# A change to a kernel

A Trainium2 kernel in raw Bass. Each change is traced through the code before it is run; then its result is given, and at the end why.

## The kernel

This version passes the check below. Parts that the changes do not touch are left out, as marked.

~~~python
from contextlib import ExitStack, contextmanager
import numpy as np
import concourse.bass as bass
from concourse import mybir
F32 = mybir.dt.float32
BF16 = mybir.dt.bfloat16
U32 = mybir.dt.uint32
ALU = mybir.AluOpType
ACT = mybir.ActivationFunctionType
AX = mybir.AxisListType
B, T, C = 4, 1024, 128
P = 128
NT = T // P
HALF = 512
NH, DH = 16, 8
GH = 4
# ... lines 17 to 110 left out
def constants():
# ... lines 112 to 123 left out
    parts += [("local_qk", np.where((k2 > q) | (q - k2 > 64), -BIG, 0.0)),
              ("shift", (k == q + 1) * 1.0), ("carry", ((q == P - 1) & (k == 0)) * 1.0), ("tri", (q <= k) * 1.0), ("ones", np.ones((P, P))),
# ... lines 126 to 137 left out
class Net:
# ... lines 139 to 145 left out
    def phase(self, kind, names):
        self.n += 1
        sems, mem = ExitStack(), ExitStack()
        S = {n: sems.enter_context(self.nc.semaphore(f"{kind}_{n}_{self.n}")) for n in names}
        self.stale, before = self.stale_next, self.sems_before
# ... lines 151 to 154 left out
        if before is not None:
# ... lines 156 to 162 left out
    def psum(self, name, shape, dt=F32):
        return self.mem.enter_context(self.nc.psum_tensor(f"{name}_{self.n}", shape, dt))
# ... lines 165 to 167 left out
def weave(*streams):
    heads = [[next(s, None), s] for s in streams]
    while True:
        left = [h for h in heads if h[0] is not None]
        if not left:
# ... lines 173 to 178 stand in the diff
        @block.sync
        def _(sp):
            for dst, src in net.loads:
                sp.dma_start(dst, src).then_inc(S["landed"], 16)
            sp.wait_ge(S["landed"], 16 * len(net.loads))
        @block.vector
        def _(dve):
            dve.wait_ge(S["landed"], 16 * len(net.loads))
            for dst, src in net.casts:
                nc.vector.tensor_copy(dst, src).then_inc(S["done"], 1)
            nc.vector.memset(net.count[:, :], 0.0).then_inc(S["done"], 1)
def layer_norm(net, src, dst_tok=None, dst_ch=None, gamma=None, beta=None, load=None, settle=None):
    nc = net.nc
    with net.phase("ln", ["landed", "stat", "var", "std", "rstd", "norm", "turned"]) as (S, blk):
        st = net.tmp("st", [P, NT, 6])
        mv = net.tmp("mv", [P, NT, 2])
        std = net.tmp("std", [P, NT])
# ... lines 196 to 201 stand in the diff
            @block.sync
            def _(sp):
                net.clear_previous(sp)
                if settle is not None:
                    sp.wait_ge(net.early[settle], 16 * PIECES)
                if load is not None:
                    sp.dma_start(src[:, :, :], load).then_inc(S["landed"], 16)
            @block.vector
            def _(dve):
                if load is not None:
# ... lines 212 to 226 left out
            def _(act):
                act.wait_ge(S["var"], NT + 1)
                nc.scalar.activation(std[:, :], std[:, :], ACT.Sqrt).then_inc(S["std"], 1)
                if dst_ch is not None:
                    for i in range(2):
                        act.wait_ge(S["turned"], i + 1)
                        if gamma is None:
                            nc.scalar.activation(dst_ch[:, i * HALF:(i + 1) * HALF], turn[:, i, :], ACT.Identity)
                        else:
                            nc.scalar.activation(dst_ch[:, i * HALF:(i + 1) * HALF], turn[:, i, :], ACT.Identity,
# ... lines 237 to 242 stand in the diff
                        last = nc.tensor.transpose(turn[:, t // 4, t % 4 * P:(t % 4 + 1) * P], out[:, t, :], net.ident)
                        if t % 4 == 3:
                            last.then_inc(S["turned"], 1)
@contextmanager
def attention_memory(net):
    with ExitStack() as keep:
        def kept(name, shape, dt=F32):
            return keep.enter_context(net.nc.sbuf_tensor(f"{name}_{net.n}", shape, dt))
        net.qs = [kept(f"qs{i}", [P, 2, GH, HALF], BF16) for i in range(2)]
        net.ks = [kept(f"ks{i}", [P, GH, T], BF16) for i in range(2)]
        net.prob = kept("prob", [P, PROBS, GH, HALF])
        net.vst = kept("vst", [P, 2, NT, GH, 32])
        net.mhalf = kept("mhalf", [P, 2, GH, 4, 2])
        net.mrow = kept("mrow", [P, 2, GH * 4])
        net.neg = kept("neg", [GH * 4, 2, 3, P], BF16)
        net.nrest = kept("nrest", [GH * 4, P])
        net.osb = kept("osb", [P, 2, HALF])
        net.rec = kept("rec", [P, 4, GH])
        net.small = kept("ffn_small", [P, SMALL])
# ... lines 262 to 264 left out
def load_stack(net, sp, g, landed):
    for r in range(3):
        for i in range(2):
            sp.dma_start(net.qs[g % 2][24 * r:24 * r + 24, i, :, :],
                         net.q_scr[GH * g:GH * g + GH, :, :, i * HALF:(i + 1) * HALF].rearrange("h a d t -> (a d) h t")).then_inc(landed, 16)
        sp.dma_start(net.ks[g % 2][24 * r:24 * r + 24, :, :],
                     net.k_scr[GH * g:GH * g + GH, r:r + 3].rearrange("h a d t -> (a d) h t")).then_inc(landed, 16)
STACKED = 16 * (6 + 3)
class Projection:
    names = ["product", "s", "value", "sum", "p1", "r1", "p2", "p3", "vmm", "vout", "ones", "k_first", "q_first", "first", "second", "k_others", "ones1"]
    def __init__(self, net, src_ch, w, bias=None, bias_s=None, rope=False):
        self.net, self.src_ch, self.w, self.bias, self.bias_s, self.rope = net, src_ch, w, bias, bias_s, rope
        self.units = [(m, c) for m in (1, 0) for c in range(2)]
        self.land = 17.0 if rope else 12.0
        flat = net.prob[:, :, :, :].rearrange("p b h c -> p (b h c)")
        self.part = [net.qs[1][:, :, :, :].rearrange("p i h c -> p (i h c)")[:, 0:3 * T].rearrange("p (a t) -> p a t", a=3),
# ... lines 281 to 285 left out
        self.S, self.pa, self.pb, self.pv = S, pa, pb, pv
    def tensor(self, pe):
        nc, S, w = self.net.nc, self.S, self.w
        for u, (m, c) in enumerate(self.units):
            yield 0.2 + 1.8 * u
            x = self.src_ch[:, c * HALF:(c + 1) * HALF]
            if u >= 2:
                pe.wait_ge(S["value"], u - 1)
# ... lines 294 to 296 left out
            last.then_inc(S["product"], 1)
        for t in range(NT):
# ... lines 299 to 302 left out
            if t % 4 == 3:
                last.then_inc(S["vmm"], 1)
    def vector(self, dve):
        net, nc, S, bias, bias_s = self.net, self.net.nc, self.S, self.bias, self.bias_s
        ta, tb, rest = self.ta, self.tb, self.rest
        for u, (m, c) in enumerate(self.units):
            cs = slice(c * HALF, (c + 1) * HALF)
            yield 2.0 + 1.9 * u
            dve.wait_ge(S["product"], u + 1)
            if self.rope:
                bq = 0.0 if bias is None else bias["qk"[m]]
                bs = 0.0 if bias_s is None else bias_s["qk"[m]]
                if u >= 2:
                    dve.wait_ge(S["sum"], u - 1)
                nc.vector.scalar_tensor_tensor(out=tb[:, u % 2, :], in0=self.pb[u % 2], scalar=bs, in1=net.rope_sin[:, cs],
                                               op0=ALU.add, op1=ALU.mult).then_inc(S["s"], 1)
                nc.vector.scalar_tensor_tensor(out=rest[:, u, :], in0=self.pa[u % 2], scalar=bq, in1=net.rope_cos[:, cs],
                                               op0=ALU.add, op1=ALU.mult).then_inc(S["value"], 1)
                dve.wait_ge(S["s"], u + 1)
                dve.wait_ge(S["value"], u + 1)
                nc.vector.tensor_tensor(ta[:, u, :], rest[:, u, :], tb[:, u % 2, :], ALU.add).then_inc(S["sum"], 1)
            else:
                nc.vector.tensor_scalar(ta[:, u, :], self.pa[u % 2], bias["qk"[m]], None, ALU.add).then_inc(S["value"], 1)
        for i in range(2):
            yield 10.5 + i
            dve.wait_ge(S["vmm"], i + 1)
            dst = net.v_tok[:, 4 * i:4 * i + 4, :]
            src = self.pv[i].rearrange("p (t c) -> p t c", t=4)
            if bias is None:
                nc.vector.tensor_copy(dst, src).then_inc(S["vout"], 1)
            else:
                nc.vector.tensor_tensor(dst, src, bias["v"].unsqueeze(1).broadcast_to([P, 4, C]), ALU.add).then_inc(S["vout"], 1)
    def scalar(self, act):
        nc, S, part = self.net.nc, self.S, self.part
        steps = sorted([(3.5 + 1.9 * u, 0, u) for u in range(4)] + [(6.3 + 1.9 * u, 1, u) for u in range(4)])
        for at, a, u in steps:
# ... lines 339 to 341 left out
            if a == 0:
                act.wait_ge(S["sum" if self.rope else "value"], u + 1)
                nc.scalar.activation(part[m][:, 0, cs], self.ta[:, u, :], ACT.Copy).then_inc(S["p1"], 1)
            else:
                act.wait_ge(S["r1"], u + 1)
                nc.scalar.activation(part[m][:, 1, cs], self.rest[:, u, :], ACT.Copy).then_inc(S["p2"], 1)
    def gpsimd(self, pool):
        net, nc, S, part = self.net, self.net.nc, self.S, self.part
        yield -1.0
        nc.gpsimd.memset(net.ks[0][64:96, :, :].bitcast(U32), 0x3F803F80).then_inc(S["ones"], 1)
        pool.wait_ge(S["ones"], 1)
        steps = sorted([(4.7 + 1.9 * u, 0, u) for u in range(4)] + [(7.4 + 1.9 * u, 1, u) for u in range(4)])
        for at, a, u in steps:
# ... lines 355 to 357 left out
            if a == 0:
                pool.wait_ge(S["p1"], u + 1)
                nc.gpsimd.tensor_tensor(self.rest[:, u, :], self.ta[:, u, :], part[m][:, 0, cs], ALU.subtract).then_inc(S["r1"], 1)
            else:
                pool.wait_ge(S["p2"], u + 1)
                nc.gpsimd.tensor_tensor(part[m][:, 2, cs], self.rest[:, u, :], part[m][:, 1, cs], ALU.subtract).then_inc(S["p3"], 1)
        yield self.land + 6.0
        pool.wait_ge(S["k_others"], 16 * 5)
        pool.wait_ge(S["v_ready"], 2)
        nc.gpsimd.memset(net.ks[1][64:96, :, :].bitcast(U32), 0x3F803F80).then_inc(S["ones1"], 1)
        pool.wait_ge(S["ones1"], 1)
    def transfers(self, sp):
        net, S, part = self.net, self.S, self.part
        ks, qs = net.ks[0], net.qs[0]
        first, others = slice(0, GH * DH), slice(GH * DH, C)
        yield -1.0
        sp.wait_ge(S["p3"], 2)
        for a in range(5):
            sp.dma_start(net.k_scr[0:GH, a], part[1][first, a % 3, :]).then_inc(S["k_first"], 16)
        sp.wait_ge(S["ones"], 1)
        sp.wait_ge(S["k_first"], 16 * 5)
        for r in range(3):
            sp.dma_start(ks[24 * r:24 * r + 24, :, :],
                         net.k_scr[0:GH, r:r + 3].rearrange("h a d t -> (a d) h t")).then_inc(S["first"], 16)
        for i in range(2):
            cs = slice(i * HALF, (i + 1) * HALF)
            sp.wait_ge(S["p3"], 3 + i)
            for a in range(3):
                sp.dma_start(net.q_scr[0:GH, a, :, cs], part[0][first, a, cs]).then_inc(S["q_first"], 16)
            sp.wait_ge(S["q_first"], 48 * (i + 1))
            for r in range(3):
                sp.dma_start(qs[24 * r:24 * r + 24, i, :, :],
                             net.q_scr[0:GH, :, :, cs].rearrange("h a d t -> (a d) h t")).then_inc(S[("first", "second")[i]], 16)
        for a in range(5):
            sp.dma_start(net.k_scr[GH:NH, a], part[1][others, a % 3, :]).then_inc(S["k_others"], 16)
        for a in range(3):
            sp.dma_start(net.q_scr[GH:NH, a], part[0][others, a, :]).then_inc(S["stored"], 16)
        sp.wait_ge(S["stored"], 16 * 3)
        sp.wait_ge(S["ones1"], 1)
        load_stack(net, sp, 1, S["stack1"])
class Clock:
    def __init__(self, marks):
        self.marks = marks
    def at(self, y):
        return y + sum(n for m, n in self.marks if m <= y)
    def inside(self, i, share):
        return self.marks[i][0] + sum(n for _, n in self.marks[:i]) + 0.99 * share * self.marks[i][1]
NEG = 5.0
def attention_layer(net, mode, scale, proj, ffn):
# ... lines 407 to 456 left out
        _, kt, q0, q1 = blocks[b]
# ... lines 458 to 512 left out
    for i, (_, kind, e, _) in enumerate(side):
# ... lines 514 to 517 left out
    with net.phase("att", names + proj.names + ffn.names) as (S, blk):
        net.stale_next = net.stale_next + ffn.used_up
        qs, ks, prob, vst, mhalf, mrow, neg, nrest, osb, rec = (net.qs, net.ks, net.prob, net.vst, net.mhalf, net.mrow, net.neg,
                                                                net.nrest, net.osb, net.rec)
        ps_st = net.psum("ps_st", [P, 3, HALF])
        ps_o = net.psum("ps_o", [P, HALF])
        mx = net.psum("mx", [P, 2, HALF])
        ffn.bank = net.psum("ff", [P, 2, HALF])
        proj.start(S, [ps_st[:, 0, :], ps_st[:, 1, :]], [mx[:, 0, :], mx[:, 1, :]], [ps_st[:, 2, :], ps_o[:, :]])
        ffn.start(S, clock)
        ffn.calm = [clock.at(y) + 0.8 for y in begin[:NB]]
# ... lines 529 to 531 left out
        def transfers(sp):
            yield -2.0
            net.clear_previous(sp)
            for e, (g, hf) in enumerate(batches):
# ... lines 536 to 543 left out
                if hf == 0 and 1 <= g and g + 1 < NG:
                    yield clock.at(begin[e]) + 0.6
                    sp.wait_ge(S["scores"], GH * (closes[e - 1] + 1))
                    load_stack(net, sp, g + 1, stack[(g + 1) % 2])
            sp.wait_ge(S["neg_landed"], 48 * NB)
        def scores(pe):
            def values(b):
# ... lines 551 to 556 left out
                pe.wait_ge(S["exped"], GH * (b + 1))
                for a, z in pieces[b]:
                    for h in range(GH):
# ... lines 560 to 562 left out
            for b, (e, kt, q0, q1) in enumerate(blocks):
                g, hf = batches[e]
                for h in range(GH):
                    u = GH * b + h
# ... lines 567 to 569 left out
                    if u == 0:
                        pe.wait_ge(S["value"], 4)
                        pe.wait_ge(S["vout"], 2)
# ... lines 573 to 575 left out
                    last = nc.tensor.matmul(ps_st[:, u % 3, 0:q1 - q0], ks[g % 2][0:KR, h, kt * P:(kt + 1) * P],
                                            qs[g % 2][0:KR, hf, h, q0 - hf * HALF:q1 - hf * HALF], start=True, stop=not masks)
                    for j, (m, a, z, c0, c1) in enumerate(masks):
                        last = nc.tensor.matmul(ps_st[:, u % 3, c0:c1], net.ident_bf, m[:, a:z], start=False, stop=(j == len(masks) - 1))
                    last.then_inc(S["scores"], 1)
                    if h == 3 and b >= 1:
                        yield values_at(b - 1)
# ... lines 583 to 588 stand in the diff
                yield at
                if i >= 2:
                    pe.wait_ge(S["mx_used"], i - 1)
                elif proj.rope:
                    pe.wait_ge(S["s"], 3 + i)
                bank = mx[:, i % 2, :]
                if kind == "fill":
                    t, k0, k1, h0, heads, _ = fills[e][n]
                    w = k1 - k0
                    if hf == 0 and n == 0:
                        if g == 0:
                            pe.wait_ge(S["first"], 16 * 6)
                            pe.wait_ge(S["vmm"], 2)
                        else:
                            pe.wait_ge(stack[g % 2], stacked(g))
                    if e == 1 and n == 0:
                        pe.wait_ge(S["second"], 16 * 3)
                    masks = max_masks(t, k0, k1)
                    for j in range(heads):
                        last = nc.tensor.matmul(bank[:, j * w:(j + 1) * w], qs[g % 2][0:R, hf, h0 + j, (t - 4 * hf) * P:(t - 4 * hf + 1) * P],
                                                ks[g % 2][0:R, h0 + j, k0:k1], start=True, stop=not masks)
                        for k, (m, a, z, c0, c1) in enumerate(masks):
                            last = nc.tensor.matmul(bank[:, j * w + c0:j * w + c1], net.ident_bf, m[:, a:z], start=False,
                                                    stop=(k == len(masks) - 1))
                    last.then_inc(S["mx_full"], 1)
                elif kind == "max":
                    pe.wait_ge(S["combined"], e + 1)
                    nc.tensor.transpose(bank[0:GH * 4, 0:P], mrow[:, hf, :], net.ident).then_inc(S["mx_full"], 1)
# ... lines 617 to 621 left out
        def exponentials(act):
            for b, (e, kt, q0, q1) in enumerate(blocks):
                for h in range(GH):
                    u = GH * b + h
                    yield score_at(b, h)
                    act.wait_ge(S["scores"], u + 1)
                    if u == 0:
                        act.wait_ge(S["p3"], 4)
                    if h == 0 and b >= PROBS:
                        act.wait_ge(S["summed"], b - PROBS + 1)
                    nc.scalar.activation(prob[:, b % PROBS, h, 0:q1 - q0], ps_st[:, u % 3, 0:q1 - q0], ACT.Exp,
# ... lines 633 to 642 left out
        def reductions(dve):
# ... lines 644 to 647 left out
            for i, (at, kind, e, n) in enumerate(side):
# ... lines 649 to 659 left out
                elif kind == "max":
# ... lines 661 to 664 left out
                    m = bank[0:GH * 4, 0:P]
# ... lines 666 to 678 left out
                else:
                    dve.wait_ge(S["mx_full"], i + 1)
                    dve.wait_ge(S["mx_used"], i)
                    o = bank.rearrange("p (t h c) -> p t h c", t=4, h=GH)
# ... lines 683 to 685 left out
                    dst = net.ctx_tok[:, 4 * hf:4 * hf + 4, g * GH * DH:(g + 1) * GH * DH].rearrange("p t (h d) -> p t h d", h=GH)
                    nc.vector.tensor_tensor(dst, o[:, :, :, 0:DH], rec[:, :, :].unsqueeze(3).broadcast_to([P, 4, GH, DH]),
                                            ALU.mult).then_inc(S["mx_used"], 1)
        def stationary_values(pool):
            yield max(proj.land, 14.0)
            pool.wait_ge(S["p3"], 4)
# ... lines 692 to 695 left out
            for g in range(NG):
                yield clock.at(begin[2 * g - 2] + 3.0) if g >= 2 else max(proj.land, 14.0) + 1.0
                if g == 0:
                    pool.wait_ge(S["vout"], 2)
                if g >= 2:
                    pool.wait_ge(S["summed"], closes[2 * g - 3] + 1)
                nc.gpsimd.tensor_copy(vst[:, g % 2, :, :, 0:DH],
                                      net.v_tok[:, :, g * GH * DH:(g + 1) * GH * DH].rearrange(
                                          "p t (h d) -> p t h d", h=GH)).then_inc(S["v_ready"], 1)
        with blk as block:
            @block.sync
            def _(sp):
# ... lines 708 to 714 stand in the diff
            @block.vector
            def _(dve):
                weave(reductions(dve), proj.vector(dve), ffn.vector(dve))
            @block.gpsimd
            def _(pool):
                weave(stationary_values(pool), proj.gpsimd(pool), ffn.gpsimd(pool))
def linear_tok(net, src_tok, w, dst_tok, bias=None, plus=None):
    nc = net.nc
    with net.phase("lin", ["turned", "ch", "product", "added"]) as (S, blk):
        turn = net.psum("turn", [P, 2, HALF])
        out = net.psum("out", [P, 2, HALF])
        ch = net.tmp("ch", [P, T])
        with blk as block:
            @block.sync
            def _(sp):
                net.clear_previous(sp)
            @block.tensor
            def _(pe):
                for i in range(2):
                    for j in range(4):
                        last = nc.tensor.transpose(turn[:, i, j * P:(j + 1) * P], src_tok[:, 4 * i + j, :], net.ident)
                    last.then_inc(S["turned"], 1)
                for i in range(2):
                    pe.wait_ge(S["ch"], i + 1)
                    for j in range(4):
                        t = 4 * i + j
                        last = nc.tensor.matmul(out[:, i, j * C:(j + 1) * C], ch[:, t * P:(t + 1) * P], w, start=True, stop=True)
                    last.then_inc(S["product"], 1)
            @block.scalar
            def _(act):
                for i in range(2):
                    act.wait_ge(S["turned"], i + 1)
                    nc.scalar.activation(ch[:, i * HALF:(i + 1) * HALF], turn[:, i, :], ACT.Copy).then_inc(S["ch"], 1)
            @block.vector
            def _(dve):
                for i in range(2):
                    dve.wait_ge(S["product"], i + 1)
                    d = dst_tok[:, 4 * i:4 * i + 4, :]
                    o = out[:, i, :].rearrange("p (t c) -> p t c", t=4)
                    if bias is None:
                        nc.vector.tensor_copy(d, o).then_inc(S["added"], 1)
                    else:
                        nc.vector.tensor_tensor(d, o, bias.unsqueeze(1).broadcast_to([P, 4, C]), ALU.add).then_inc(S["added"], 1)
                if plus is not None:
                    dve.wait_ge(S["added"], 2)
                    nc.vector.tensor_tensor(dst_tok[:, :, :], dst_tok[:, :, :], plus[:, :, :], ALU.add).then_inc(S["added"], 1)
def gate_update(net, g_tok):
# ... lines 762 to 768 stand in the diff
            @block.scalar
            def _(act):
                for i in range(2):
                    nc.scalar.activation(act_g[:, 4 * i:4 * i + 4, :], g_tok[:, 4 * i:4 * i + 4, :], ACT.Silu).then_inc(S["silu"], 1)
            @block.vector
            def _(dve):
                for i in range(2):
                    ts = slice(4 * i, 4 * i + 4)
                    dve.wait_ge(S["silu"], i + 1)
                    nc.vector.tensor_tensor(act_g[:, ts, :], act_g[:, ts, :], net.s_tok[:, ts, :], ALU.mult).then_inc(S["product"], 1)
                    dve.wait_ge(S["product"], i + 1)
                    nc.vector.tensor_tensor(net.x_tok[:, ts, :], net.x_tok[:, ts, :], act_g[:, ts, :], ALU.add).then_inc(S["sum"], 1)
# ... lines 781 to 784 left out
        self.net, self.out_tok, self.used_up = net, out_tok, []
# ... lines 786 to 792 left out
        self.S = S
    def transfers(self, sp):
        net, S = self.net, self.S
# ... lines 796 to 805 left out
        net, nc, S, W = self.net, self.net.nc, self.S, self.net.W
# ... lines 807 to 829 left out
        nc, S = self.net.nc, self.S
# ... lines 831 to 839 left out
        nc, S, W = self.net.nc, self.S, self.net.W
# ... lines 841 to 874 left out
class Router:
# ... lines 876 to 882 left out
        net, S, E = self.net, self.S, self.E
# ... lines 884 to 889 left out
        S = self.S
        yield 2.0
        act.wait_ge(S["ff_soft"], 3)
        self.net.nc.scalar.activation(self.lg, self.lg, ACT.Exp, scale=1.0 / temp).then_inc(S["ff_exp"], 1)
    def route_vector(self, dve, gate_b):
        net, nc, S, E = self.net, self.net.nc, self.S, self.E
# ... lines 896 to 899 left out
        nc.vector.tensor_tensor(lg, self.bank[:, 0, 0:NT * E].rearrange("p (t e) -> p t e", e=E),
                                gate_b.unsqueeze(1).broadcast_to([P, NT, E]), ALU.add).then_inc(S["ff_soft"], 1)
# ... lines 902 to 933 left out
        self.net, self.out_tok = net, out_tok
# ... lines 935 to 949 left out
        self.S, self.clock = S, clock
# ... lines 951 to 955 left out
        net, S = self.net, self.S
# ... lines 957 to 963 left out
        net, nc, S, E = self.net, self.net.nc, self.S, self.E
# ... lines 965 to 1005 left out
        nc, S = self.net.nc, self.S
# ... lines 1007 to 1018 left out
        net, nc, S, W, E = self.net, self.net.nc, self.S, self.net.W, self.E
# ... lines 1020 to 1063 left out
def relu_ffn(net):
# ... lines 1065 to 1067 left out
    with net.phase("relu_ffn", ["hid", "act", "outp", "biased", "sum"]) as (S, blk):
# ... lines 1069 to 1071 left out
        with blk as block:
            @block.sync
            def _(sp):
                net.clear_previous(sp)
            @block.tensor
            def _(pe):
                for u, (c, j) in enumerate(units):
                    if u >= 4:
                        pe.wait_ge(S["act"], u - 3)
                    nc.tensor.matmul(ph[:, u % 4, :], W("l2_w1")[:, j * P:(j + 1) * P], net.in_ch[:, c * HALF:(c + 1) * HALF],
                                     start=True, stop=True).then_inc(S["hid"], 1)
                for c in range(2):
                    pe.wait_ge(S["act"], FB * (c + 1))
                    for t in range(4 * c, 4 * c + 4):
                        for j in range(FB):
                            last = nc.tensor.matmul(po[:, c, t % 4 * C:(t % 4 + 1) * C], h[:, j, t * P:(t + 1) * P],
                                                    W("l2_w2", FB, j), start=(j == 0), stop=(j == FB - 1))
                    last.then_inc(S["outp"], 1)
            @block.scalar
            def _(act):
                for u, (c, j) in enumerate(units):
                    act.wait_ge(S["hid"], u + 1)
                    nc.scalar.activation(h[:, j, c * HALF:(c + 1) * HALF], ph[:, u % 4, :], ACT.Relu,
                                         bias=W("l2_b1", FB, j)).then_inc(S["act"], 1)
            @block.vector
            def _(dve):
                nc.vector.tensor_tensor(net.s_tok[:, :, :], net.s_tok[:, :, :], W("l2_b2").unsqueeze(1).broadcast_to([P, NT, C]),
                                        ALU.add).then_inc(S["biased"], 1)
                dve.wait_ge(S["biased"], 1)
                for c in range(2):
                    ts = slice(4 * c, 4 * c + 4)
                    dve.wait_ge(S["outp"], c + 1)
                    nc.vector.tensor_tensor(net.s_tok[:, ts, :], po[:, c, :].rearrange("p (t c) -> p t c", t=4),
                                            net.s_tok[:, ts, :], ALU.add).then_inc(S["sum"], 1)
class SwitchFfn(Router):
# ... lines 1107 to 1112 left out
        self.net, self.out_tok = net, out_tok
# ... lines 1114 to 1137 left out
        self.S, self.clock = S, clock
# ... lines 1139 to 1145 left out
        net, S = self.net, self.S
# ... lines 1147 to 1153 left out
        net, nc, S, E, CAP = self.net, self.net.nc, self.S, self.E, self.CAP
# ... lines 1155 to 1172 left out
    def vector(self, dve):
        net, nc, S, E, CAP = self.net, self.net.nc, self.S, self.E, self.CAP
# ... lines 1175 to 1178 left out
        nc.vector.tensor_tensor(mask, net.K("iota8").unsqueeze(1).broadcast_to([P, NT, E]),
                                net.top_i[:, :, 0:1].broadcast_to([P, NT, E]), ALU.is_equal).then_inc(S["ff_mask"], 1)
# ... lines 1181 to 1225 left out
        nc, S, CAP, FB = self.net.nc, self.S, self.CAP, self.FB
# ... lines 1227 to 1237 left out
    def tensor(self, pe):
        net, nc, S, W, E, CAP, FB = self.net, self.net.nc, self.S, self.net.W, self.E, self.CAP, self.FB
# ... lines 1240 to 1245 left out
        nc.tensor.matmul(self.bank[:, 0, tot:2 * tot], net.K("ones"), masks, start=True, stop=True).then_inc(S["ff_cum"], 1)
# ... lines 1247 to 1298 left out
def mamba(net, tables):
# ... lines 1300 to 1303 left out
    with ExitStack() as keep:
# ... lines 1305 to 1314 left out
        with net.phase("m_proj", ["zero", "pre", "padded", "conv", "silu", "turned", "tok", "zmm", "z", "dtmm", "step", "exp", "ln", "nega"]) as (S, blk):
# ... lines 1316 to 1320 left out
            v = net.tmp("v", [P, NT, H])
            na = net.tmp("na", [P, H])
            pp = net.psum("pp", [P, 2, HALF])
# ... lines 1324 to 1329 stand in the diff
                m = blocks[j][1]
                act.wait_ge(S["conv"], 4 * (j + 1))
                nc.scalar.activation(dest[j], acc[0:m, j % 2, :], ACT.Silu).then_inc(S["silu"], 1)
# ... lines 1333 to 1339 left out
            with blk as block:
                @block.sync
                def _(sp):
                    net.clear_previous(sp)
                @block.gpsimd
                def _(pool):
                    nc.gpsimd.memset(xp[:, :, 0:3], 0.0).then_inc(S["zero"], 1)
                @block.tensor
                def _(pe):
# ... lines 1349 to 1367 left out
                    for k, (j, i) in enumerate(turns):
                        m = blocks[j][1]
                        pe.wait_ge(S["silu"], j + 1)
                        if k >= 2:
                            pe.wait_ge(S["tok"], k - 1)
                        for q in range(4):
# ... lines 1374 to 1379 stand in the diff
                    nc.scalar.activation(e[:, :, :], e[:, :, :], ACT.Exp, scale=-1.0).then_inc(S["exp"], 1)
                    nc.scalar.activation(na[:, :], W("l3_alog"), ACT.Exp).then_inc(S["nega"], 1)
                    act.wait_ge(S["step"], 3)
# ... lines 1383 to 1398 left out
                def _(dve):
                    dve.wait_ge(S["dtmm"], 1)
                    nc.vector.tensor_tensor(u[:, :, :], pdt[:, :, :], W("l3_dtb").unsqueeze(1).broadcast_to([P, NT, H]), ALU.add).then_inc(S["step"], 1)
# ... lines 1402 to 1420 left out
                    step(nc.vector.scalar_tensor_tensor(out=da[:, :, :], in0=dt[:, :, :], scalar=-1.0,
                                                        in1=na[:, :].unsqueeze(1).broadcast_to([P, NT, H]), op0=ALU.mult, op1=ALU.mult))
# ... lines 1423 to 1435 left out
        with net.phase("m_decay", ["cums", "step", "exp", "state0"]) as (S, blk):
# ... lines 1437 to 1439 left out
            wend = kept("m_wend", [P, NT, H])
            xdt = kept("m_xdt", [P, NT, DI])
            xw = kept("m_xw", [P, NT, DI])
# ... lines 1443 to 1448 stand in the diff
                    net.clear_previous(sp)
                @block.tensor
                def _(pe):
# ... lines 1452 to 1457 stand in the diff
                    p_tot = pcum[:, NT * H:2 * NT * H].rearrange("p (t h) -> p t h", h=H)
                    wide = lambda a: a[:, :, :].rearrange("p t h -> p (t h)").unsqueeze(2).broadcast_to([P, NT * H, D])
                    heads = lambda a: a[:, :, :].rearrange("p t (h d) -> p (t h) d", h=H)
# ... lines 1461 to 1471 left out
                def _(act):
                    act.wait_ge(S["step"], 3)
                    nc.scalar.activation(ecum[:, :, :], cum[:, :, :], ACT.Exp).then_inc(S["exp"], 1)
                    nc.scalar.activation(wend[:, :, :], wend[:, :, :], ACT.Exp).then_inc(S["exp"], 1)
                    nc.scalar.activation(etot[:, :, :], etot[:, :, :], ACT.Exp).then_inc(S["exp"], 1)
        with net.phase("m_scan", ["skip", "skipped", "gated", "sq", "rows", "diff", "decay", "gmm", "mt", "intra", "inter", "smm", "scaled", "state", "part", "y"]) as (S, blk):
# ... lines 1478 to 1482 left out
            pr = net.psum("pr", [P, 2, H, P])
            pg = net.psum("pg", [P, 2, HALF])
            py = net.psum("py", [P, 2, HALF])
            pn = net.psum("pn", [P, 2, HALF])
            with blk as block:
                @block.sync
                def _(sp):
                    net.clear_previous(sp)
                @block.gpsimd
                def _(pool):
                    for t in range(NT):
                        nc.gpsimd.tensor_tensor(x_tok[:, t, :].rearrange("p (h d) -> p h d", h=H), x_tok[:, t, :].rearrange("p (h d) -> p h d", h=H),
                                                W("l3_dv").unsqueeze(2).broadcast_to([P, H, D]), ALU.mult).then_inc(S["skip"], 1)
                        pool.wait_ge(S["skip"], t + 1)
                        pool.wait_ge(S["y"], t + 1)
                        nc.gpsimd.tensor_tensor(y_tok[:, t, :], y_tok[:, t, :], x_tok[:, t, :], ALU.add).then_inc(S["skipped"], 1)
                        pool.wait_ge(S["skipped"], t + 1)
                        nc.gpsimd.tensor_tensor(y_tok[:, t, :], y_tok[:, t, :], z_tok[:, t, :], ALU.mult).then_inc(S["gated"], 1)
                    pool.wait_ge(S["gated"], NT)
# ... lines 1502 to 1532 left out
                def _(act):
                    def squares(t):
                        act.wait_ge(S["gated"], t + 1)
                        if t >= 2:
                            act.wait_ge(S["sq"], t - 1)
                        nc.scalar.activation(junk[:, t % 2, :], y_tok[:, t, :], ACT.Square, accum_out=ss[:, t:t + 1]).then_inc(S["sq"], 1)
                    for t in range(NT):
                        act.wait_ge(S["diff"], t + 1)
                        nc.scalar.activation(ex[:, t % 2, :, :], ex[:, t % 2, :, :], ACT.Exp).then_inc(S["decay"], 1)
                        if t >= 3:
                            squares(t - 3)
                    for t in range(NT - 3, NT):
                        squares(t)
# ... lines 1546 to 1589 left out
                def _(sp):
                    net.clear_previous(sp)
                    sp.dma_start(net.tabs[:, :, :], tables).then_inc(S["tabs"], 16)
                    sp.wait_ge(S["tabs"], 16)
# ... lines 1594 to 1611 left out
                def _(act):
                    act.wait_ge(S["step"], 1)
                    nc.scalar.activation(ss[:, :], ss[:, :], ACT.Sqrt).then_inc(S["std"], 1)
                    for k in range(4):
                        act.wait_ge(S["turned"], k + 1)
                        nc.scalar.activation(ych[:, k % 2, k // 2 * HALF:(k // 2 + 1) * HALF], pt[:, k, :], ACT.Copy).then_inc(S["ch"], 1)
# ... lines 1618 to 1639 left out
            def _(sp):
                net.clear_previous(sp)
            @block.tensor
            def _(pe):
                for t in range(NT):
                    last = nc.tensor.matmul(ps[:, t, :], net.K("shift"), src[:, t, HC:C], start=True, stop=(t == 0))
                    if t > 0:
                        last = nc.tensor.matmul(ps[:, t, :], net.K("carry"), src[:, t - 1, HC:C], start=False, stop=True)
                last.then_inc(S["mm"], 1)
            @block.scalar
            def _(act):
                nc.scalar.activation(dst[:, :, 0:HC], src[:, :, 0:HC], ACT.Copy).then_inc(S["low"], 1)
            @block.vector
            def _(dve):
                dve.wait_ge(S["mm"], 1)
                nc.vector.tensor_copy(dst[:, :, HC:C], ps[:, :, :]).then_inc(S["high"], 1)
def local_block(net, d):
# ... lines 1657 to 1662 left out
    with ExitStack() as keep:
# ... lines 1664 to 1669 left out
        with net.phase("l_qkv", ["turned", "first", "ch_lo", "ch_hi", "qkmm", "vmm", "sq", "v", "sums", "kstd", "qstd", "prod", "rot", "clamp",
# ... lines 1671 to 1685 left out
            with blk as block:
# ... lines 1687 to 1702 left out
                def _(pe):
# ... lines 1704 to 1729 left out
                    pe.wait_ge(S["first"], 1)
                    for n, (m, g, i) in enumerate(pairs):
# ... lines 1732 to 1747 left out
                        nc.tensor.matmul(pv[:, n % 2, :], ch[:, n * P:(n + 1) * P], W(f"l3_wqkv{d}")[:, 2 * IN:3 * IN], start=True,
                                         stop=True).then_inc(S["vmm"], 1)
# ... lines 1750 to 1756 left out
                def _(act):
# ... lines 1758 to 1766 left out
                    for n in range(NT):
# ... lines 1768 to 1774 left out
                        act.wait_ge(S["vmm"], n + 1)
# ... lines 1776 to 1779 left out
                def _(dve):
# ... lines 1781 to 1793 left out
                    nc.vector.memset(ch[high, 0:1], 0.0).then_inc(S["first"], 1)
# ... lines 1795 to 1821 left out
                def _(pool):
                    for n in range(NT):
                        for s in range(2):
                            pool.wait_ge(S["prod"], 4 * n + s + 3)
                            nc.gpsimd.tensor_tensor(o[:, n % 4, s, :], o[:, n % 4, s, :], x[:, n % 2, s, :],
                                                    (ALU.subtract, ALU.add)[s]).then_inc(S["rot"], 1)
        with net.phase("l_att", ["zero", "s", "raw", "max", "exp", "exped", "tp", "copied", "o", "inv", "norm"]) as (S, blk):
# ... lines 1829 to 1840 left out
            def normalise(dve, t):
# ... lines 1842 to 1847 left out
                nc.vector.tensor_tensor(o_tok[:, t, :].rearrange("p (h d) -> p h d", h=H), po[:, t % 2, :].rearrange("p (h d) -> p h d", h=H),
                                        inv[:, :].unsqueeze(2).broadcast_to([P, H, D]), ALU.mult).then_inc(S["norm"], 1)
            with blk as block:
                @block.sync
                def _(sp):
                    net.clear_previous(sp)
                @block.tensor
                def _(pe):
                    def scores(u):
# ... lines 1857 to 1880 left out
                    def weigh(w):
# ... lines 1882 to 1886 left out
                        first = 1 if t == 0 else 0
# ... lines 1888 to 1904 left out
                def _(act):
                    for u, (t, g) in enumerate(units):
                        lo = lows(t)
                        act.wait_ge(S["max"], u + 1)
                        if u >= 2:
                            act.wait_ge(S["tp"], 2 * (u - 1))
                        if g == 0 and t >= 2:
                            act.wait_ge(S["inv"], t - 1)
                        for i in range(4):
                            c = at(i)
                            nc.scalar.activation(pr[:, u % 2, c, lo:2 * P], ps[:, u % 2, c, lo:2 * P], ACT.Exp, bias=nm[:, u % 2, c:c + 1],
                                                 scale=rq[:, t * H + 4 * g + c:t * H + 4 * g + c + 1],
                                                 accum_out=den[:, t % 2, 4 * g + i:4 * g + i + 1]).then_inc(S["exped"], 1)
                @block.vector
                def _(dve):
                    def maxima(u):
                        t, g = units[u]
                        dve.wait_ge(S["s"], u + 1)
                        if u >= 2:
                            dve.wait_ge(S["exped"], 4 * (u - 1))
                        nc.vector.tensor_reduce(nm[:, u % 2, :], ps[:, u % 2, :, lows(t):2 * P], AX.X, ALU.max, negate=True).then_inc(S["raw"], 1)
                        dve.wait_ge(S["raw"], u + 1)
                        nc.vector.tensor_tensor(nm[:, u % 2, :], nm[:, u % 2, :], rq[:, t * H + 4 * g:t * H + 4 * g + 4], ALU.mult).then_inc(S["max"], 1)
# ... lines 1928 to 1941 left out
        with net.phase("l_wo", ["turned", "ch", "mm", "sum"]) as (S, blk):
# ... lines 1943 to 1945 left out
            with blk as block:
                @block.sync
                def _(sp):
                    net.clear_previous(sp)
                @block.tensor
                def _(pe):
# ... lines 1952 to 1958 left out
                    for t in range(NT):
# ... lines 1960 to 1962 left out
                        if t >= 2:
                            pe.wait_ge(S["sum"], t - 1)
# ... lines 1965 to 1969 left out
                def _(act):
                    for t in range(NT):
                        act.wait_ge(S["turned"], t + 1)
                        if t >= 2:
                            act.wait_ge(S["mm"], t - 1)
                        nc.scalar.activation(och[:, t % 2, :], pt[:, t % 2, :], ACT.Copy).then_inc(S["ch"], 1)
                @block.vector
                def _(dve):
                    for t in range(NT):
                        dve.wait_ge(S["mm"], t + 1)
                        nc.vector.tensor_tensor(net.xn_tok[:, t, :], po[:, t % 2, 0:C], net.xn_tok[:, t, :], ALU.add).then_inc(S["sum"], 1)
    shift_tokens(net, net.xn_tok, net.ctx_tok)
    layer_norm(net, net.ctx_tok, None, net.in_ch, gamma=W(f"l3_lg{d}"), beta=W(f"l3_lb{d}"))
    units = [(c, j) for c in range(2) for j in range(3)]
    with net.phase("l_ffn", ["mm", "gelu", "hid", "outp", "biased", "sum"]) as (S, blk):
# ... lines 1985 to 1989 left out
        with blk as block:
            @block.sync
            def _(sp):
                net.clear_previous(sp)
# ... lines 1994 to 2010 left out
            def _(act):
                for u, (c, j) in enumerate(units):
                    c0, m = hb[j]
                    act.wait_ge(S["mm"], u + 1)
                    if u >= 2:
                        act.wait_ge(S["hid"], u - 1)
                    nc.scalar.activation(gg[0:m, u % 2, :], pg[0:m, u % 2, :], ACT.Gelu, bias=W(f"l3_b1g{d}", 3, j)[0:m, :]).then_inc(S["gelu"], 1)
            @block.vector
            def _(dve):
# ... lines 2020 to 2028 left out
                for c in range(2):
                    dve.wait_ge(S["outp"], c + 1)
                    nc.vector.tensor_tensor(net.xn_tok[:, 4 * c:4 * c + 4, :], po[:, c, :].rearrange("p (t c) -> p t c", t=4),
                                            net.xn_tok[:, 4 * c:4 * c + 4, :], ALU.add).then_inc(S["sum"], 1)
LAYERS = 4
def build(nc, x, out, packs, streams, consts, const_where, local):
    ctx = ExitStack()
    with ctx:
        net = Net(nc, ctx)
        resident = [net.sbuf(f"w{i}", [P, p.shape[1]]) for i, (p, _) in enumerate(packs)]
        net.streams = streams
        net.stream = net.sbuf("stream", [P, max(p.shape[1] for p, _ in streams)])
# ... lines 2041 to 2052 left out
        net.W, net.K = W, K
        net.loads = [(table[:, :], consts)] + [(b[:, :], p) for b, (p, _) in zip(resident, packs)]
        net.ident, net.rope_cos, net.rope_sin = K("ident"), K("rope_cos"), K("rope_sin")
        net.casts = []
# ... lines 2057 to 2061 left out
        net.ident_bf = exact_bf16("ident")
        net.later_qk, net.later_kq = exact_bf16("later_qk"), exact_bf16("later_kq")
        net.band_qk, net.band_kq = exact_bf16("band_qk"), exact_bf16("band_kq")
        net.local_qk = exact_bf16("local_qk")
        net.x_tok = net.sbuf("x_tok", [P, NT, C])
        net.xn_tok = net.sbuf("xn_tok", [P, NT, C])
        net.s_tok = net.sbuf("s_tok", [P, NT, C])
        net.g_tok = net.sbuf("g_tok", [P, NT, C])
        net.ctx_tok = net.sbuf("ctx_tok", [P, NT, C])
        net.v_tok = net.sbuf("v_tok", [P, NT, C])
        net.top = net.sbuf("top", [P, NT, 8])
        net.top_i = net.sbuf("top_i", [P, NT, 8])
        net.count = net.sbuf("count", [P, 8])
        net.xn_ch = net.sbuf("xn_ch", [P, T])
        net.in_ch = net.sbuf("in_ch", [P, T])
        net.q_scr = nc.dram_tensor("q_scr", [NH, 3, DH, T], BF16, kind="Internal").ap()
        net.k_scr = nc.dram_tensor("k_scr", [NH, 5, DH, T], BF16, kind="Internal").ap()
        net.y_scr = nc.dram_tensor("y_scr", [T, C], F32, kind="Internal").ap()
        load_constants(net)
        root = DH ** -0.5
        with nc.Fori(0, B) as b:
            rows = x[b].rearrange("(t p) c -> p t c", p=P)
            layer_norm(net, net.x_tok, None, net.xn_ch, load=rows)
            with attention_memory(net):
                proj = Projection(net, net.xn_ch, {k: W("l0_w" + k) for k in ("q", "qs", "k", "ks", "v")}, rope=True)
# ... lines 2087 to 2089 left out
            if LAYERS >= 2:
                layer_norm(net, net.x_tok, None, net.xn_ch)
                with attention_memory(net):
                    proj = Projection(net, net.xn_ch, {k: W("l1_w" + k) for k in ("q", "k", "v")},
# ... lines 2094 to 2097 left out
            if LAYERS >= 3:
                layer_norm(net, net.x_tok, net.xn_tok, net.xn_ch)
                layer_norm(net, net.xn_tok, None, net.in_ch, gamma=W("l2_g1"), beta=W("l2_be1"))
                with attention_memory(net):
                    proj = Projection(net, net.in_ch, {k: W("l2_w" + k) for k in ("q", "qs", "k", "ks", "v")},
# ... lines 2103 to 2120 left out
        def _(sp):
            net.clear_previous(sp)
            sp.dma_start(dst, net.x_tok[:, :, :]).then_inc(S["written"], 16)
            sp.wait_ge(S["written"], 16)
    with net.phase("end", []) as (S, blk), blk as block:
        @block.sync
        def _(sp):
            net.clear_previous(sp)
    net.end_of_row()
def kernel(**inputs):
# ... lines 2131 to 2134 left out
    def feed(name, a):
        arrays[name] = np.ascontiguousarray(a)
        return nc.dram_tensor(name, arrays[name].shape, mybir.dt.from_np(arrays[name].dtype), kind="ExternalInput").ap()
# ... lines 2138 to 2153 left out
~~~

## The check

Each version is built for the chip and then run in the instruction-level simulator with its race detector on. The run must end, and the outputs must be finite and agree with the reference within bounds. A version can fail by a data race, a semaphore race, a deadlock, NaN or inf, wrong values, a read of memory that it has not written, or a refusal by the build. The simulator fills memory that was never written with NaN and refuses most reads of bytes that still belong to an earlier tile.

## Change 1, to the kernel above

~~~diff
--- before.py
+++ after.py
@@ -173,6 +173,9 @@
             return
         first = min(left, key=lambda h: h[0])
         first[0] = next(first[1], None)
+def keep_clock(net, bank, n):
+    for _ in range(n):
+        net.nc.tensor.matmul(bank, net.ident_bf, net.ident_bf.unsqueeze(1).broadcast_to([P, 4, P]), start=True, stop=True)
 def load_constants(net):
     nc = net.nc
     with net.phase("load", ["landed", "done"]) as (S, blk), blk as block:
@@ -196,6 +199,7 @@
         rstd = net.tmp("rstd", [P, NT])
         out = net.tmp("nrm", [P, NT, C]) if dst_tok is None else dst_tok
         turn = net.psum("turn", [P, 2, HALF])
+        spare = net.psum("spare", [P, HALF])
         if settle is not None:
             net.stale_next = net.stale_next + [net.early[settle]]
         with blk as block:
@@ -237,6 +241,7 @@
                                                  scale=gamma, bias=beta)
             @block.tensor
             def _(pe):
+                keep_clock(net, spare[:, :], 8 if load is None else 16)
                 if dst_ch is not None:
                     for t in range(NT):
                         pe.wait_ge(S["norm"], t + 1)
@@ -583,6 +588,11 @@
                         values(b - 1)
             yield values_at(len(blocks) - 1)
             values(len(blocks) - 1)
+        def warming(pe):
+            yield proj.land - 0.5
+            pe.wait_ge(S["value"], 4)
+            pe.wait_ge(S["first"], 48)
+            keep_clock(net, ps_st[:, 0, :], 14)
         def maxima(pe):
             for i, (at, kind, e, n) in enumerate(side):
                 g, hf = batches[e]
@@ -708,7 +718,7 @@
                 weave(transfers(sp), proj.transfers(sp), ffn.transfers(sp))
             @block.tensor
             def _(pe):
-                weave(scores(pe), maxima(pe), proj.tensor(pe), ffn.tensor(pe))
+                weave(scores(pe), warming(pe), maxima(pe), proj.tensor(pe), ffn.tensor(pe))
             @block.scalar
             def _(act):
                 weave(exponentials(act), proj.scalar(act), ffn.scalar(act))
@@ -762,7 +772,11 @@
     nc = net.nc
     with net.phase("gate", ["silu", "product", "sum"]) as (S, blk):
         act_g = net.tmp("act_g", [P, NT, C])
+        spare = net.psum("spare", [P, HALF])
         with blk as block:
+            @block.tensor
+            def _(pe):
+                keep_clock(net, spare[:, :], 12)
             @block.sync
             def _(sp):
                 net.clear_previous(sp)
@@ -1324,6 +1338,7 @@
             pt = net.psum("pt", [P, 2, HALF])
             pz = net.psum("pz", [P, 2, HALF])
             pdt = net.psum("pdt", [P, NT, H])
+            spare = net.psum("spare", [P, HALF])
             dest = [xs[:, 0, :], xs[:, 1, :], b_ch[:, :], c_ch[:, :]]
             turns = [(j, i) for j in range(3) for i in range(2)]
             def silu(act, j):
@@ -1374,6 +1389,7 @@
                             last = nc.tensor.transpose(pt[:, k % 2, q * m:(q + 1) * m], dest[j][:, (4 * i + q) * P:(4 * i + q + 1) * P],
                                                        net.ident[0:m, 0:m])
                         last.then_inc(S["turned"], 1)
+                    keep_clock(net, spare[:, :], 12)
                 @block.scalar
                 def _(act):
                     act.wait_ge(S["step"], 2)
@@ -1443,6 +1459,7 @@
             state = kept("m_state", [N, 2, DI])
             ss = kept("m_ss", [P, NT])
             pcum = net.psum("pcum", [P, HALF])
+            spare = net.psum("spare", [P, HALF])
             with blk as block:
                 @block.sync
                 def _(sp):
@@ -1452,6 +1469,7 @@
                     flat = da[:, :, :].rearrange("p t h -> p (t h)")
                     nc.tensor.matmul(pcum[:, 0:NT * H], net.K("tri"), flat, start=True, stop=True)
                     nc.tensor.matmul(pcum[:, NT * H:2 * NT * H], net.K("ones"), flat, start=True, stop=True).then_inc(S["cums"], 1)
+                    keep_clock(net, spare[:, :], 12)
                 @block.vector
                 def _(dve):
                     p_cum = pcum[:, 0:NT * H].rearrange("p (t h) -> p t h", h=H)
~~~

### Trace

1. The hunks, in order.
   - `keep_clock(net, bank, n)`: n TensorE matmuls, stationary `net.ident_bf`, moving a [P, 4, P] broadcast of it, into `bank`. No increment.
   - `layer_norm`: new PSUM tensor `spare` [P, 512], then 8 or 16 such matmuls at the head of the tensor block.
   - `attention_layer`: new stream `warming`, with waits on `value` >= 4 and `first` >= 48, then 14 matmuls into `ps_st[:, 0, :]`.
   - The tensor `weave` gains `warming(pe)` in second place.
   - `gate_update`: `spare`, and a new tensor block with 12 matmuls.
   - `m_proj`: `spare`, and 12 matmuls after the last transposes.
   - `m_decay`: `spare`, and 12 matmuls after the two cumulative products.

2. Operands of `keep_clock`. The stationary operand is [128, 128] BF16. The moving operand is 4 * 128 = 512 columns, with a zero step on the middle dim. The output is 512 fp32 = 2048 bytes, exactly one bank, within the 512-column limit. Both inputs start at partition 0 in SBUF, the output is PSUM, and `start=True` overwrites. The moving view is 3-D and the output 2-D, but element counts per partition match. The bytes of `ident_bf` come from `exact_bf16("ident")`, whose body is left out; `net.casts` is executed in `load_constants` before the row loop, and existing mask matmuls read the same name. Values are finite.

3. PSUM space. `layer_norm`: `turn` 2 banks + `spare` 1 = 3. `gate`: no PSUM tensor is printed besides `spare`, 1. `m_proj`: `pp` 2, `pt` 2, `pz` 2, `pdt` NT * H fp32; H is not printed, but `pcum` [P, 512] in the next phase holds 2 * NT * H values, so NT * H <= 256 and `pdt` fits in one bank. With `spare` the total is 8 of 8. `m_decay`: 1 + 1 = 2. The attention phase allocates nothing new: 3 + 1 + 2 + 2 = 8. No bank is short.

4. Is `spare` in conflict with another engine? It occupies its own bank in each phase and nothing reads it, so no same-phase reader can collide. Across phases the bank may have been read by the previous phase's VectorE. In `linear_tok` the first PE instructions also write `turn` with no wait, so the phase boundary has to order previous readers for that write too. The body of `phase` is partly left out; nothing printed shows an opening. In `m_proj` the added matmuls follow `last.then_inc(S["turned"], 1)` on the same queue, so no producer is held before its increment. In `m_decay` they follow `S["cums"]` likewise.

5. `warming` and bank `ps_st[:, 0, :]`. `proj.start` gives `pa` = `ps_st` banks 0 and 1. The projection units are u = 0..3, with `self.pa[u % 2]` read by VectorE at u = 0 and 2 for bank 0. Each `pa` read increments `value` on completion, in both the rope and the plain branch. `pe.wait_ge(S["value"], 4)` therefore covers every `pa` read. `pv` lies in `ps_st[:, 2, :]` and `ps_o`, which is untouched.

6. Could a real score in bank 0 be overwritten? `warming` sits at `proj.land - 0.5`: 16.5 with rope, 11.5 without. Score u = 0 writes `ps_st[:, 0, ...]` at a time set by `begin[0]`, which is left out. If it is later than `land - 0.5`, the fillers are issued first, and the Trainium skill states that matmuls start and complete in program order. The score matmul with `start=True` then overwrites. ScalarE waits for `scores` >= 1 before reading. The printed lines show no fault here, though the timing constant itself is unseen.

7. Could `warming` deadlock? `value` = 4 needs products 1 to 4, issued by the projection at 0.2, 2.0, 3.8 and 5.6, all before 11.5. `first` = 48 needs SP past `p3` >= 2, `ones` >= 1 and `k_first` >= 80. `p3` depends on ScalarE and GpSimd work for u = 0 and 1, whose inputs are those products. Nothing on that chain needs a later PE instruction. There is no cycle.

8. What increments `first`? SP issues three loads into `ks` rows 0..71, each `.then_inc(S["first"], 16)`. Then, for i = 0, it issues three loads into `qs[..., 0, ...]`, which use `S[("first", "second")[i]]`, again `first`, 16 each. The total is 96. The existing PE wait is `pe.wait_ge(S["first"], 16 * 6)`, the full sum. The new wait is for 48, half of it.

9. Are the three q loads ordered after the three k loads have completed? Between the groups SP executes `sp.wait_ge(S["p3"], 3 + i)`, then three stores on `q_first`, then `sp.wait_ge(S["q_first"], 48 * (i + 1))`. None of these waits on `first`. `p3` = 3 comes from GpSimd and depends on the projection. `q_first` = 48 proves that the q stores landed, and does not prove that the k loads have completed. All six DMAs on `first` can thus be in flight together.

10. Does issue on the same SP queue supply the order? The Trainium skill's DMA page says completion is not FIFO per issuing engine, and warns that two DMAs in flight sharing one semaphore let a wait for the earlier total pass on the later DMA's engine increments. A possible sequence: k loads 0 and 1 contribute 32, k load 2 is late, q load 0 contributes 16, and `first` reaches 48. Another sequence reaches 48 with the three k loads alone. Different increments meet the same wait.

11. Is there an ordering from the PE side that removes the ambiguity? SP would have to hold the q loads until PE has passed the 48 wait, and no printed SP wait ahead of the q loads depends on `warming`, which has no increment. So the q loads' increments are unordered with the PE wait. Compare `q_first`: its wait at 48 is executed by SP itself before issuing the next three stores, so only three DMAs can meet it. `k_first` is waited at its full 80, and `second` at its full 48. The new wait is the only printed one of this kind that stops partway through unordered DMA increments.

12. Would the ambiguity harm data? The fillers read only `ident_bf`, never `ks`, and the true k and q consumers still wait for 96. Values stay right; the fault is purely in the semaphore, which the race detector checks by itself.

13. Weighing. The banks, operands and other fillers close on printed lines. The remaining fault is `pe.wait_ge(S["first"], 48)` against six unordered DMA increments of 16, present in every attention layer and met already in the first. It follows from the program's order relation and needs no unlucky schedule if the detector judges by ordering. No data fault precedes it. The forecast is a semaphore race at this wait; the residual chance of passing is that the detector reports only mixes that actually occur.

Verdict before the run: it fails with a semaphore race (chance of passing: 22 in 100).

### Result

The version failed with a semaphore race.

~~~text
SemaphoreRace: SP (I-236) increments semaphore 142:att_first_3 from 48 to 64 and is not ordered after PE (I-365)'s wait for it >= 48, which can be met by SP (I-228) (incremented it to 16), SP (I-229) (incremented it to 32), SP (I-230) (incremented it to 48) and also by SP (I-229) (incremented it to 32), SP (I-230) (incremented it to 48) and this update: on hardware the wait may pass after either.
~~~

## Trying a fix

Steps 8 to 11 found this fault. In semaphore 142, `att_first_3`, I-228 to I-230 bring the count to 48; SP's I-236 then adds 16, unordered after PE's I-365 wait. The filler gate needs a complete count; `k_first` has one at 80, earlier than the q loads.

~~~diff
--- before.py
+++ after.py
@@ -592,5 +592,5 @@
             yield proj.land - 0.5
             pe.wait_ge(S["value"], 4)
-            pe.wait_ge(S["first"], 48)
+            pe.wait_ge(S["k_first"], 16 * 5)
             keep_clock(net, ps_st[:, 0, :], 14)
         def maxima(pe):
~~~

The printed code gives `k_first` five increments of 16, so a wait for 80 counts all of them and nothing can substitute. SP already waits for that count before the k loads, so no cycle is added. The fillers read only `ident_bf`, and the readers of `ks` and `qs` keep their wait for 96. PSUM use is unchanged. The remaining risk is the unseen score time against bank 0, or another fault hidden behind this one. Chance of passing: 88 in 100.

The patched version passed the check.

The run confirms that `k_first` >= 80 removes the race and that no second fault shows in the simulator; the patched version was not run on a chip. The patch cures the fault, since all five increments are counted. It gives up the tie to the landed `ks` loads: the fillers may now start before SP has issued them. Waiting for `first` >= 96 would be another full total, but later.

## Why change 1 failed

The deciding rule, which the race detector applies in the message: where the increments are of equal size, as here, one that a wait does not count is safe only when it is ordered after the wait or after the increments that the wait counted. Before the change, PE's printed wait on `first` took the full 16 * 6, so no increment was left uncounted.

On a chip the wait could pass early, but `keep_clock` reads only `net.ident_bf`, and its bank is guarded by `value` >= 4. The real fill still waited for 16 * 6, so only the checker objects.

The trace in hindsight. The forecast was right, and steps 8 to 11 decided it. `sp.wait_ge(S["q_first"], 48 * (i + 1))` at i = 0 also stops at 48 of 96, but SP itself executes that wait before it issues the later three stores, as step 11 says. Step 6 rested on the left-out `begin[0]`, step 4 on the left-out phase body, step 2 on `exact_bf16`; the patched version passed with all three unchanged. The first result settles the residual doubt of step 13: possible mixes are reported.

To carry over. When a wait takes a partial total of a semaphore whose increments are of equal size, check that each increment it does not count is ordered after that wait or after the increments it counts; otherwise order that increment so, or wait for a full total, on this semaphore or on one that only an earlier group raises.
